# A change to a kernel

A Trainium2 kernel in raw Bass. Each change is traced through the code before it is run; then its result is given, and at the end why.

## The kernel

This version passes the check below. Lines that stand in the diff are not repeated here, as marked.

~~~python
from contextlib import ExitStack
import numpy as np
import concourse.bass as bass
from concourse import mybir
F32 = mybir.dt.float32
F32R = mybir.dt.float32r
I16 = mybir.dt.int16
I32 = mybir.dt.int32
ALU = mybir.AluOpType
ACT = mybir.ActivationFunctionType
P = 128
BATCH = 512
D = 128
TABLES = 26
SLOTS = TABLES + 1
# ... lines 16 to 36 stand in the diff
ROW_PITCH = 40
# ... lines 38 to 77 stand in the diff
        pairs_s = sb("pairs_s", [P, K_TILES, K_PAIRS])
        pairs = sb("pairs", [P, K_TILES, P])
        w_sb = sb("w_sb", [P, W_END])
        w1_sum = sb("w1_sum", [P, HID1])
        col_sb = sb("col_sb", [P, columns.shape[1]])
        h1 = sb("h1", [P, HID1 // P, P])
        h2 = sb("h2", [P, HID2 // P, P])
        table_load = sb("table_load", [1, 2])
        y_row = sb("y_row", [1, BATCH])
        prod = ctx.enter_context(nc.psum_tensor("prod", [P, MATMULS, SLOT_PITCH], F32))
        half_bank = [prod[:, h * MATMULS // 2:(h + 1) * MATMULS // 2, :].rearrange("p j g -> p (j g)")
                     for h in range(2)]
        bank = [ctx.enter_context(nc.psum_tensor(f"bank{i}", [P, 512], F32)) for i in range(6)]
        l1_bank = [bank[0], bank[1]]
        pt_bank = [bank[2], half_bank[0], half_bank[1]]
        y_bank = bank[2]
# ... lines 94 to 119 stand in the diff
        s_ready_act = sem("s_ready_act")
        s_ready_dve = sem("s_ready_dve")
        s_tr = sem("s_tr")
        s_pack = [sem(f"s_pack{g}") for g in range(NG)]
        s_prod = sem("s_prod")
        s_blk = sem("s_blk")
        s_wrap = sem("s_wrap")
        s_pick = [sem(f"s_pick{k}") for k in range(K_TILES)]
        s_ptr = sem("s_ptr")
        s_pair = [sem(f"s_pair{k}") for k in range(K_TILES)]
        s_l1 = sem("s_l1")
        s_h1_act = sem("s_h1_act")
        s_h1_dve = sem("s_h1_dve")
        s_l2 = sem("s_l2")
        s_h2_act = sem("s_h2_act")
        s_h2_dve = sem("s_h2_dve")
        s_l3 = sem("s_l3")
        s_y = sem("s_y")
        s_out = sem("s_out")
        blocks = inter_s[:, 0:SLOTS * ROW_PITCH].rearrange("s (g f) -> s g f", f=ROW_PITCH)
        def part_of(part, slots, r):
            n = n_rows[r] * D
            return part[:, r // 2 % slots, r % 2 * n:(r % 2 + 1) * n]
        def raw(r):
# ... lines 144 to 159 stand in the diff
            return rows.rearrange("s (g f) -> s g f", g=K_ROWS)[:, :, 0:HALF]
        def picked(k):
            return pairs_s[:, k, :].rearrange("s (g f) -> s g f", g=K_ROWS)
        def slots(first, n):
# ... lines 164 to 173 stand in the diff
            return (slots(first, n), known[:, first:first + n, t * P:(t + 1) * P].rearrange(
                "d f (q j) -> d q j f", q=QUADS))
# ... lines 176 to 204 stand in the diff
        @block.gpsimd
        def _(pool):
            nc.gpsimd.memset(ident[:], 0.0).then_inc(s_zero, 1)
            pool.wait_ge(s_zero, 1)
# ... lines 209 to 264 stand in the diff
                    if g >= T_BANKS:
                        pe.wait_ge(s_pack[g - T_BANKS], p + 1)
# ... lines 267 to 279 stand in the diff
                                        weights[:, n * P:(n + 1) * P], x,
                                        start=(weights is w1_sum and n % 2 == 0), stop=last,
                                        skip_group_check=True)
            def dense_part(samples):
                for n in range(HID1 // P):
# ... lines 285 to 292 stand in the diff
            for r in range(SPREAD):
                nc.tensor.matmul(id_bank[r][:], row_of[:, r, :], id_exact[:], start=True, stop=True
# ... lines 295 to 312 stand in the diff
                for i in range(MATMULS):
                    for q in range(QUADS):
                        x = xT[:, i, q, 0:SLOTS]
                        mm = nc.tensor.matmul(prod[SLOT_PITCH * q:SLOT_PITCH * q + SLOTS, i, 0:SLOTS], x, x,
                                              start=True, stop=True)
                mm.then_inc(s_prod, 1)
                turn_next(p, (0, 1))
                for k in range(K_TILES):
                    pe.wait_ge(s_pick[k], p)
                    if k == 0:
                        pe.wait_ge(s_y, p)
                    nc.tensor.transpose(pt_bank[k][0:K_PAIRS, 0:P], pairs_s[:, k, :],
                                        ident[:]).then_inc(s_ptr, 1)
                pe.wait_ge(s_pair[0], p)
                for n in range(HID1 // P):
                    layer1(n, w1_pairs(0), pairs[0:K_PAIRS, 0, :], False)
                for n in range(HID1 // P):
                    for k in range(1, K_TILES):
                        if n == 0:
                            pe.wait_ge(s_pair[k], p)
# ... lines 333 to 339 stand in the diff
                        for c in (2 * half, 2 * half + 1):
                            first = W2 + c * HID2 + m * P
                            mm = nc.tensor.matmul(l2_bank[m][:, 0:P], w_sb[:, first:first + P], h1[:, c, :],
# ... lines 343 to 359 stand in the diff
                                          h2[:, m, :], start=(m == 0), stop=(m == HID2 // P - 1))
                mm.then_inc(s_l3, 1)
        @block.vector
# ... lines 363 to 428 stand in the diff
                if t >= 1:
                    dve.wait_ge(s_pick[1], t)
                for rows in (slice(0, K_ROWS), slice(K_ROWS, SLOTS)):
                    nc.vector.transpose(blocks[:, rows, 0:MATMULS],
                                        prod[:, :, rows].rearrange("p j g -> p g j")).then_inc(s_blk, 1)
                dve.wait_ge(s_blk, 2 * t + 2)
                nc.vector.tensor_copy(blocks[:, SLOTS - HALF:SLOTS, SLOTS:SLOTS + HALF],
                                      blocks[:, SLOTS - HALF:SLOTS, 0:HALF]).then_inc(s_wrap, 1)
                dve.wait_ge(s_wrap, t + 1)
                nc.vector.tensor_copy(picked(2), partners(2)).then_inc(s_pick[2], 1)
                if more:
# ... lines 440 to 448 stand in the diff
                    h = nc.vector.tensor_scalar(h1[:, n, :], l1_bank[1][:, (n - 2) * P:(n - 1) * P],
                                                col_sb[:, B1 + n:B1 + n + 1], 0.0, ALU.add, ALU.max)
                h.then_inc(s_h1_dve, 1)
                if more:
                    pack_group(t + 1, 2)
# ... lines 454 to 518 stand in the diff
                    if k == 0:
                        act.wait_ge(s_blk, 2 * t + 1)
                    else:
                        act.wait_ge(s_wrap, t + 1)
                    nc.scalar.copy(picked(k), partners(k)).then_inc(s_pick[k], 1)
                for k in (0, 1):
                    act.wait_ge(s_ptr, t * K_TILES + k + 1)
# ... lines 526 to 552 stand in the diff
    import concourse.bacc as bacc
    from concourse.bass_utils import run_bass_kernel_spmd
    tables = [np.asarray(inputs[f"tbl_{f}"]) for f in range(TABLES)]
    by_size = sorted(range(TABLES), key=lambda f: tables[f].shape[0])
    small = by_size[:RESIDENT]
    large = sorted(by_size[RESIDENT:])
    feature = [0] + [f + 1 for f in small + large]
    def padded(a, rows):
        return np.pad(a, ((0, rows - a.shape[0]), (0, 0)))
    per_part = {f: -(-tables[f].shape[0] // P) for f in small}
    resident = {f: padded(tables[f], P * per_part[f]) for f in small}
    row_of = {}
    for a in range(SLOTS):
        for b in range(a + 1, SLOTS):
            row_of[a, b] = D + len(row_of)
    order = []
    for g in range(SLOTS):
        for k in range(1, HALF + 1):
            a, b = feature[g], feature[(g + k) % SLOTS]
            order.append(row_of[min(a, b), max(a, b)])
    w1 = np.asarray(inputs["W_top1"])
    w2 = np.asarray(inputs["W_top2"])
    pair_rows = w1[order].reshape(K_TILES, K_PAIRS, HID1)
    ids = np.asarray(inputs["ids"])
    per_tile = ids.reshape(TILES, P, TABLES)
    columns = [np.asarray(inputs[name]).reshape(-1, P).T for name in ("b_top1", "b_top2", "W_top3")]
# ... lines 579 to 591 stand in the diff
        "columns": np.concatenate(columns + row_id, axis=1),
    }
    nc = bacc.Bacc("TRN2", target_bir_lowering=False, num_devices=1)
    sent, aps = {}, {}
    for name, a in arrays.items():
        a = np.ascontiguousarray(a)
# ... lines 598 to 606 stand in the diff
~~~

## The check

Each version is built for the chip and then run in the instruction-level simulator with its race detector on. The run must end, and the outputs must be finite and agree with the reference within bounds. A version can fail by a data race, a semaphore race, a deadlock, NaN or inf, wrong values, a read of memory that it has not written, or a refusal by the build. The simulator fills memory that was never written with NaN and refuses most reads of bytes that still belong to an earlier tile.

## Change 1, to the kernel above

~~~diff
--- before.py
+++ after.py
@@ -16,21 +16,19 @@
 SLOT_PITCH = 32
 HID1, HID2 = 512, 256
 TILES = BATCH // P
-EARLY, LATE = 8, 4
-RESIDENT = EARLY + LATE
+RESIDENT = 11
 GATHERED = TABLES - RESIDENT
-COLUMNS = LATE + GATHERED
-FIRST_SLOT = 1 + EARLY
-FIRST_GROUPS = [(0, 4), (4, 4), (8, 4), (12, 4), (16, 2)]
-LATER_GROUPS = [(4, 4), (8, 4), (12, 3), (15, 2), (17, 1)]
-NG = 5
+FIRST_SLOT = 1 + RESIDENT
+GROUPS = [(0, 4), (4, 4), (8, 4), (12, 3)]
+NG = len(GROUPS)
 T_BANKS = 3
-PAIRS = [(r, r + 1) for r in range(0, RESIDENT, 2)]
-EARLY_PAIRS = EARLY // 2
+PAIRS = [tuple(range(r, min(r + 2, RESIDENT))) for r in range(0, RESIDENT, 2)]
 RAW_PAIRS = 3
 SPLIT_PAIRS = 2
 MASKS = 6
+PIECE = 4
 AHEAD = 3
+ON_ACT = [0, 2, 1, 0, 0, 0]
 QUADS = 4
 MATMULS = P // QUADS
 HALF = (SLOTS - 1) // 2
@@ -38,40 +36,38 @@
 K_ROWS = 9
 K_PAIRS = K_ROWS * HALF
 K_TILES = SLOTS // K_ROWS
-EARLY_GROUPS = [[0], [1], [2, 3], []]
 SPREAD = 6
-MASKS_AHEAD = 3
-WARM_UP, WARM_KEEP = 2, 4
+WARM_UP, WARM_KEEP = 4, 2
 KNOWN_ON_DVE = 6
 B1, B2, W3, ROW_ID = 0, HID1 // P, HID1 // P + HID2 // P, HID1 // P + 2 * (HID2 // P)
 W1D, W1P, W2, W_END = 0, 2 * HID1, (2 + K_TILES) * HID1, (2 + K_TILES) * HID1 + (HID1 // P) * HID2
-def build(nc, dense_t, ids, spread_ids, other_ids, early, late, gathered, weights, columns, out):
-    n_rows = [a.shape[1] // (2 * D) for a in early for _ in range(2)] + [t.shape[0] // P for t in late]
-    assert all(n_rows[a] == n_rows[b] for a, b in PAIRS)
+def build(nc, dense_t, ids, spread_ids, other_ids, resident, gathered, weights, columns, out):
+    n_rows = [a.shape[1] // (len(p) * D) for a, p in zip(resident, PAIRS) for _ in p]
     kinds = sorted(set(n_rows))
     row_id = {n: ROW_ID + sum(kinds[:i]) for i, n in enumerate(kinds)}
     most = max(n_rows)
-    first_step = [sum(n_rows[a] for a, _ in PAIRS[:b]) for b in range(len(PAIRS) + 1)]
-    single = n_rows[0]
-    assert AHEAD <= single and 2 * MASKS > single
-    def masks_to(step):
-        return step + min(step, single)
+    first_step = [sum(n_rows[p[0]] for p in PAIRS[:b]) for b in range(len(PAIRS) + 1)]
+    pieces = n_rows[0] // PIECE
+    assert n_rows[0] == n_rows[1] == pieces * PIECE
+    def made_on_dve(b, k):
+        return first_step[b] + k + 1 - sum(ON_ACT[:b + 1])
     with ExitStack() as ctx:
         def sb(name, shape, dt=F32):
             return ctx.enter_context(nc.sbuf_tensor(name, shape, dt))
         def sem(name):
             return ctx.enter_context(nc.semaphore(name))
         ids_sb = sb("ids_sb", [P, ids.shape[1]], I32)
-        emb = sb("emb", [P, COLUMNS + GATHERED, D])
+        emb = sb("emb", [P, 2 * GATHERED, D])
         ident = sb("ident", [P, P])
         table = sb("table", [P, RAW_PAIRS, 2 * most * D])
         high = sb("high", [P, SPLIT_PAIRS, 2 * most * D], F32R)
         low = sb("low", [P, SPLIT_PAIRS, 2 * most * D], F32R)
         ids_h = sb("ids_h", [P, RESIDENT, BATCH], I16)
         id_rows = sb("id_rows", [SPREAD, BATCH], I16)
-        id_exact = sb("id_exact", [SPREAD, BATCH], F32R)
-        row_of = sb("row_of", [SPREAD, SPREAD, P], F32R)
+        id_exact = sb("id_exact", [P, BATCH], F32R)
+        row_of = sb("row_of", [P, SPREAD, P], F32R)
         mask = sb("mask", [P, MASKS, 2, BATCH], F32R)
+        apart = sb("apart", [P, 2, BATCH], I16)
         known = sb("known", [D, 1 + RESIDENT, BATCH])
         xT = sb("xT", [D, MATMULS, QUADS, SLOT_PITCH])
         inter_s = sb("inter_s", [P, SLOTS * (ROW_PITCH + 1) + 1])
@@ -94,26 +90,33 @@
         t_bank = [bank[3], bank[4], bank[5]]
         l2_bank = half_bank
         id_bank = l1_bank + t_bank + [y_bank]
-        look_banks = [l1_bank, half_bank, l1_bank, half_bank, [t_bank[0], t_bank[2]], half_bank]
+        look_banks = [l1_bank, half_bank] * 3
         s_ids = sem("s_ids")
+        s_warm = sem("s_warm")
         s_spread_ids = sem("s_spread_ids")
         s_other_ids = sem("s_other_ids")
+        s_id_zero = sem("s_id_zero")
         s_id_exact = sem("s_id_exact")
         s_row_of = sem("s_row_of")
         s_spread = sem("s_spread")
         s_ids_h = sem("s_ids_h")
-        s_table = [sem(f"s_table{i}") for i in range(1 + len(PAIRS))]
+        s_ids_h_dve = sem("s_ids_h_dve")
+        s_piece = [sem(f"s_piece{i}") for i in range(2 * pieces)]
+        s_table = {b: sem(f"s_table{b}") for b in range(1, len(PAIRS))}
         s_dense = sem("s_dense")
         s_w = sem("s_w")
         s_col = sem("s_col")
-        s_gather_first = [sem(f"s_gather_first{g}") for g in range(NG)]
         s_gather = [[sem(f"s_gather{i}_{g}") for g in range(NG)] for i in range(2)]
         s_first = sem("s_first")
         s_zero = sem("s_zero")
         s_ident = sem("s_ident")
         s_w1sum = sem("s_w1sum")
         s_mask = sem("s_mask")
+        s_apart = sem("s_apart")
+        s_mask_act = sem("s_mask_act")
         s_used = sem("s_used")
+        s_high_piece = sem("s_high_piece")
+        s_low_piece = sem("s_low_piece")
         s_high = sem("s_high")
         s_low = sem("s_low")
         s_known = sem("s_known")
@@ -144,16 +147,19 @@
             return part_of(table, RAW_PAIRS, r)
         def split(part, r):
             return part_of(part, SPLIT_PAIRS, r)
-        def samples(b):
-            return slice(0 if b < EARLY_PAIRS else P, BATCH)
+        def piece(part, i):
+            n = PIECE * D
+            return part(i % 2)[:, i // 2 * n:(i // 2 + 1) * n]
+        def raw_piece(i):
+            n = PIECE * D
+            first = (i % 2 * n_rows[0] + i // 2 * PIECE) * D
+            return resident[0][:, first:first + n]
         def looked(r):
-            n = BATCH - samples(r // 2).start
-            return look_banks[r // 2][r % 2][:, 0:n]
-        def made(step, b):
-            return mask[:, step % MASKS, :, samples(b)]
-        def made_single(r, k):
-            i = r * single + k
-            return mask[:, i // 2 % MASKS, i % 2, :]
+            return look_banks[r // 2][r % 2][:, 0:BATCH]
+        def made(step):
+            return mask[:, step % MASKS, :, :]
+        def spread_by_act(r):
+            return r + (r == 0)
         def partners(k):
             first = (ROW_PITCH + 1) * K_ROWS * k + 1
             rows = inter_s[:, first:first + K_ROWS * (ROW_PITCH + 1)]
@@ -164,10 +170,8 @@
             return xT[:, :, :, first:first + n].rearrange("d j q f -> d q j f")
         def group_bank(g):
             return t_bank[g % T_BANKS]
-        def groups(t):
-            return LATER_GROUPS if t else FIRST_GROUPS
         def pack(t, g):
-            first, n = groups(t)[g]
+            first, n = GROUPS[g]
             return (slots(FIRST_SLOT + first, n),
                     group_bank(g)[:, 0:n * P].rearrange("d (f q j) -> d q j f", f=n, q=QUADS))
         def pack_known(t, first, n):
@@ -176,29 +180,27 @@
         def pack_looked(r):
             return (slots(1 + r, 1), looked(r)[:, 0:P].rearrange("d (f q j) -> d q j f", f=1, q=QUADS))
         def keep_looked(r):
-            return known[:, 1 + r, samples(r // 2)], looked(r)
+            return known[:, 1 + r, :], looked(r)
         def rows(t, c):
-            return emb[:, c if t % 2 == 0 else COLUMNS - LATE + c, :]
+            return emb[:, t % 2 * GATHERED + c, :]
         def w1_pairs(k):
             return w_sb[0:K_PAIRS, W1P + k * HID1:W1P + (k + 1) * HID1]
         block = ctx.enter_context(nc.Block())
         @block.sync
         def _(sp):
             sp.dma_start(ids_sb[:], ids).then_inc(s_ids, 16)
-            n = single * D
-            for r in range(2):
-                sp.dma_start(raw(r), early[0][:, r * n:(r + 1) * n]).then_inc(s_table[r], 16)
-            for b in range(1, EARLY_PAIRS):
+            for i in range(2 * pieces):
+                sp.dma_start(piece(raw, i), raw_piece(i)).then_inc(s_piece[i], 16)
+            for b in range(1, len(PAIRS)):
                 if b == RAW_PAIRS:
                     sp.dma_start(ids_h[:, SPREAD:, :], other_ids.partition_broadcast(P)).then_inc(s_other_ids, 16)
                     sp.dma_start(known[:, 0, :], dense_t).then_inc(s_dense, 16)
-                    sp.wait_ge(s_low, 2)
-                sp.dma_start(table[:, b % RAW_PAIRS, 0:2 * n_rows[2 * b] * D], early[b]).then_inc(s_table[1 + b], 16)
-            sp.dma_start(w_sb[:], weights).then_inc(s_w, 16)
-            for r in range(EARLY, RESIDENT):
-                sp.wait_ge(s_low, 2 * (r // 2 - RAW_PAIRS) + 2)
-                sp.dma_start(raw(r), late[r - EARLY].rearrange("(p k) d -> p (k d)", p=P)
-                             ).then_inc(s_table[1 + r // 2], 16)
+                    sp.wait_ge(s_low_piece, 2 * pieces)
+                elif b > RAW_PAIRS:
+                    sp.wait_ge(s_low, 2 * (b - RAW_PAIRS))
+                sp.dma_start(table[:, b % RAW_PAIRS, 0:resident[b].shape[1]], resident[b]).then_inc(s_table[b], 16)
+                if b == RAW_PAIRS:
+                    sp.dma_start(w_sb[:], weights).then_inc(s_w, 16)
             sp.wait_ge(s_y, 1 + TILES)
             sp.dma_start(out.rearrange("b o -> o b"), y_row[:]).then_inc(s_out, 16)
             sp.wait_ge(s_out, 16)
@@ -209,56 +211,95 @@
             nc.gpsimd.affine_select(out=ident[:], in_=ident[:], compare_op=ALU.not_equal, fill=1.0, base=0,
                                     pattern=[[-1, P]], channel_multiplier=1).then_inc(s_ident, 1)
             pool.wait_ge(s_ids, 16)
+            def hold(t, i):
+                if (t, i) == (1, 0):
+                    pool.wait_ge(s_used, first_step[2])
+                if (t, i) == (1, 8):
+                    pool.wait_ge(s_used, first_step[3] + 2)
+                if (t, i) == (2, 0):
+                    pool.wait_ge(s_used, first_step[4] + 3)
+                if (t, i) == (2, 6):
+                    pool.wait_ge(s_used, first_step[5] + 3)
+                if (t, i) == (2, 10):
+                    pool.wait_ge(s_prod, 1)
+                if (t, i) == (3, 0):
+                    pool.wait_ge(s_l1, 2)
+                if (t, i) == (3, 4):
+                    pool.wait_ge(s_prod, 2)
+                if (t, i) == (3, 9):
+                    pool.wait_ge(s_l1, 4)
+                if (t, i) == (3, 13):
+                    pool.wait_ge(s_prod, 3)
             for t in range(TILES):
-                column = COLUMNS + (t - 1) * GATHERED - LATE if t else 0
-                for g, (first, n) in enumerate(groups(t)):
+                for g, (first, n) in enumerate(GROUPS):
                     if t >= 2:
-                        turned = [h for h, (c, m) in enumerate(groups(t - 2)) if c < first + n]
-                        pool.wait_ge(s_tr, NG * (t - 2) + turned[-1] + 1)
+                        pool.wait_ge(s_tr, NG * (t - 2) + g + 1)
                     for c in range(first, first + n):
+                        hold(t, c)
+                        i = t * GATHERED + c
                         nc.gpsimd.indirect_dma_start(
                             out=rows(t, c), out_offset=None, in_=gathered[c],
-                            in_offset=bass.IndirectOffsetOnAxis(ap=ids_sb[:, column + c:column + c + 1], axis=0),
-                        ).then_inc(s_gather[t % 2][g] if t else s_gather_first[g], 16)
+                            in_offset=bass.IndirectOffsetOnAxis(ap=ids_sb[:, i:i + 1], axis=0),
+                        ).then_inc(s_gather[t % 2][g], 16)
         @block.tensor
         def _(pe):
+            def upper(r, k):
+                nc.tensor.matmul(looked(r), split(high, r)[:, k * D:(k + 1) * D], made(k)[:, r, :],
+                                 start=(k == 0), stop=False)
+            def lower(r, k):
+                return nc.tensor.matmul(looked(r), split(low, r)[:, k * D:(k + 1) * D], made(k)[:, r, :],
+                                        start=False, stop=(k == n_rows[r] - 1))
             def look_up_first():
-                for r in range(2):
-                    pe.wait_ge(s_high, r + 1)
-                    for k in range(single):
-                        pe.wait_ge(s_mask, r * single + k + 1)
-                        nc.tensor.matmul(looked(r), split(high, r)[:, k * D:(k + 1) * D], made_single(r, k),
-                                         start=(k == 0), stop=False)
-                        if k == AHEAD - 1:
-                            pe.wait_ge(s_low, r + 1)
-                        for i in range(0 if k == AHEAD - 1 else k, k + 1) if k >= AHEAD - 1 else ():
-                            nc.tensor.matmul(looked(r), split(low, r)[:, i * D:(i + 1) * D], made_single(r, i),
-                                             start=False, stop=(i == single - 1)).then_inc(s_used, 1)
+                for i in range(pieces):
+                    first = i * PIECE
+                    ahead = range(first, first + (AHEAD if i == 0 else 1))
+                    for r in PAIRS[0]:
+                        pe.wait_ge(s_high_piece, 2 * i + r + 1)
+                        for k in ahead:
+                            if r == 0:
+                                pe.wait_ge(s_mask, k + 1)
+                            upper(r, k)
+                    for r in PAIRS[0]:
+                        pe.wait_ge(s_low_piece, 2 * i + r + 1)
+                        for k in ahead:
+                            mm = lower(r, k)
+                            if r == 1:
+                                mm.then_inc(s_used, 1)
+                    for k in range(first + len(ahead), first + PIECE):
+                        pe.wait_ge(s_mask, k + 1)
+                        for r in PAIRS[0]:
+                            upper(r, k)
+                        for r in PAIRS[0]:
+                            mm = lower(r, k)
+                        mm.then_inc(s_used, 1)
             def look_up(b):
                 n = n_rows[2 * b]
                 for k in range(n):
                     step = first_step[b] + k
-                    pe.wait_ge(s_mask, masks_to(step + 1))
-                    if k == 0:
-                        pe.wait_ge(s_high, 2 * b + 2)
-                    for r in PAIRS[b]:
-                        for part in (high, low):
-                            if k == 0 and part is low:
-                                pe.wait_ge(s_low, r + 1)
+                    if k < ON_ACT[b]:
+                        pe.wait_ge(s_mask_act, sum(ON_ACT[:b]) + k + 1)
+                    else:
+                        pe.wait_ge(s_mask, made_on_dve(b, k))
+                    for part, s_part in ((high, s_high), (low, s_low)):
+                        for r in PAIRS[b]:
+                            if k == 0:
+                                pe.wait_ge(s_part, r - 1)
                             mm = nc.tensor.matmul(looked(r), split(part, r)[:, k * D:(k + 1) * D],
-                                                  made(step, b)[:, r % 2, :],
+                                                  made(step)[:, r % 2, :],
                                                   start=(k == 0 and part is high),
                                                   stop=(k == n - 1 and part is low))
                     mm.then_inc(s_used, 1)
             def turn(t, g):
-                first, n = groups(t)[g]
+                first, n = GROUPS[g]
                 for i in range(n):
                     mm = nc.tensor.transpose(group_bank(g)[:, i * P:(i + 1) * P], rows(t, first + i), ident[:])
                 mm.then_inc(s_tr, 1)
             def turn_first(g):
                 if g >= T_BANKS:
                     pe.wait_ge(s_pack[g - T_BANKS], 1)
-                pe.wait_ge(s_gather_first[g], 16 * FIRST_GROUPS[g][1])
+                else:
+                    pe.wait_ge(s_ids_h, spread_by_act(id_bank.index(t_bank[g])))
+                pe.wait_ge(s_gather[0][g], 16 * GROUPS[g][1])
                 turn(0, g)
             def turn_next(p, some):
                 def bank_free(g):
@@ -267,13 +308,13 @@
                 with nc.tensor.If(p == 2):
                     for g in some:
                         bank_free(g)
-                        pe.wait_ge(s_gather[0][g], 16 * LATER_GROUPS[g][1])
+                        pe.wait_ge(s_gather[0][g], 32 * GROUPS[g][1])
                         turn(2, g)
                 with nc.tensor.Else():
                     with nc.tensor.If(p < TILES):
                         for g in some:
                             bank_free(g)
-                            pe.wait_ge(s_gather[1][g], (p + 1) * (8 * LATER_GROUPS[g][1]))
+                            pe.wait_ge(s_gather[1][g], (p + 1) * (8 * GROUPS[g][1]))
                             turn(1, g)
             def layer1(n, weights, x, last):
                 return nc.tensor.matmul(l1_bank[n // 2][:, (n % 2) * P:(n % 2 + 1) * P],
@@ -285,8 +326,8 @@
                     layer1(n, w1_sum, known[:, 0, samples], False)
             def keep_busy(n):
                 for _ in range(n):
-                    nc.tensor.matmul(half_bank[1][:, 0:P], ident[:], ident[:], start=True, stop=True)
-            pe.wait_ge(s_ident, 1)
+                    nc.tensor.matmul(half_bank[1][:, 0:P], pairs[:, 0, :], pairs[:, 0, :], start=True, stop=True)
+            pe.wait_ge(s_warm, 1)
             keep_busy(WARM_UP)
             pe.wait_ge(s_row_of, 1)
             pe.wait_ge(s_id_exact, 1)
@@ -295,18 +336,17 @@
                                  ).then_inc(s_spread, 1)
             keep_busy(WARM_KEEP)
             look_up_first()
-            pe.wait_ge(s_ids_h, SPREAD)
-            for b in range(EARLY_PAIRS):
+            pe.wait_ge(s_ident, 1)
+            for b in range(1, len(PAIRS)):
+                if b <= NG:
+                    turn_first(b - 1)
                 if b >= 2:
                     pe.wait_ge(s_known, 2 * b - 2)
-                if b >= 1:
-                    look_up(b)
-                for g in EARLY_GROUPS[b]:
-                    turn_first(g)
-            pe.wait_ge(s_known, 6)
+                look_up(b)
+            pe.wait_ge(s_known, 2 * len(PAIRS) - 2)
+            pe.wait_ge(s_ids_h, spread_by_act(SPREAD - 1))
             pe.wait_ge(s_w1sum, 1)
             dense_part(slice(0, P))
-            turn_first(NG - 1)
             with nc.tensor.Fori(1, TILES + 1) as p:
                 pe.wait_ge(s_ready_act, p)
                 pe.wait_ge(s_ready_dve, p)
@@ -333,7 +373,7 @@
                         mm = layer1(n, w1_pairs(k), pairs[0:K_PAIRS, k, :], k == K_TILES - 1)
                     if n % 2:
                         mm.then_inc(s_l1, 1)
-                turn_next(p, (2, 3))
+                turn_next(p, (2,))
                 for half in range(2):
                     pe.wait_ge((s_h1_act, s_h1_dve)[half], p)
                     for m in range(HID2 // P):
@@ -343,17 +383,9 @@
                                                   start=(c == 0), stop=(c == HID1 // P - 1))
                         if half == 1:
                             mm.then_inc(s_l2, 1)
+                turn_next(p, (3,))
                 with nc.tensor.If(p < TILES):
                     dense_part(bass.ds((p % TILES) * P, P))
-                turn_next(p, (4,))
-                with nc.tensor.If(p == 1):
-                    pe.wait_ge(s_pack[2], 2)
-                    pe.wait_ge(s_pack[3], 2)
-                    pe.wait_ge(s_h2_act, 1)
-                    pe.wait_ge(s_h2_dve, 1)
-                    for b in range(EARLY_PAIRS, len(PAIRS)):
-                        look_up(b)
-                    pe.wait_ge(s_known, 8)
                 for m in range(HID2 // P):
                     pe.wait_ge((s_h2_act, s_h2_dve)[m], p)
                     mm = nc.tensor.matmul(y_bank[0:1, 0:P], col_sb[:, W3 + m:W3 + m + 1],
@@ -363,66 +395,64 @@
         def _(dve):
             def pack_group(t, g):
                 dve.wait_ge(s_tr, t * NG + g + 1)
-                nc.vector.tensor_copy(*pack(t, g)).then_inc(s_ready_dve if g == 4 and t != 1 else s_pack[g], 1)
-            def mask_first(r, k):
-                i = r * single + k
-                if i >= 2 * MASKS:
-                    dve.wait_ge(s_used, i - 2 * MASKS + 1)
-                row = row_id[single] + k
-                nc.vector.tensor_scalar(made_single(r, k), ids_h[:, r, :], col_sb[:, row:row + 1], None,
-                                        ALU.is_equal).then_inc(s_mask, 1)
+                nc.vector.tensor_copy(*pack(t, g)).then_inc(s_ready_dve if g == 2 else s_pack[g], 1)
             def make_mask(b, k):
                 step = first_step[b] + k
                 if step >= MASKS:
-                    dve.wait_ge(s_used, masks_to(step - MASKS + 1))
-                row = row_id[n_rows[2 * b]] + k
-                nc.vector.tensor_scalar(made(step, b), ids_h[:, 2 * b:2 * b + 2, samples(b)],
-                                        col_sb[:, row:row + 1], None, ALU.is_equal).then_inc(s_mask, 1)
+                    dve.wait_ge(s_used, step - MASKS + 1)
+                row, n = row_id[n_rows[2 * b]] + k, len(PAIRS[b])
+                nc.vector.tensor_scalar(made(step)[:, 0:n, :], ids_h[:, 2 * b:2 * b + n, :], col_sb[:, row:row + 1], None,
+                                        ALU.is_equal).then_inc(s_mask, 1)
             def lower_part(r):
                 b = r // 2
                 if b >= SPLIT_PAIRS:
-                    dve.wait_ge(s_used, masks_to(first_step[b - SPLIT_PAIRS + 1]))
-                dve.wait_ge(s_high, r + 1)
+                    dve.wait_ge(s_used, first_step[b - SPLIT_PAIRS + 1])
+                dve.wait_ge(s_high, r - 1)
                 nc.vector.tensor_tensor(split(low, r), raw(r), split(high, r).bitcast(F32),
                                         ALU.subtract).then_inc(s_low, 1)
-            def take_and_keep_last(b):
-                dve.wait_ge(s_used, masks_to(first_step[b + 1]))
-                nc.vector.tensor_copy(*pack_looked(2 * b))
-                kept = nc.vector.tensor_copy(*keep_looked(2 * b))
-                if b >= EARLY_PAIRS:
-                    kept.then_inc(s_ready_dve, 1)
+            def lower_pieces(i):
+                for j in (2 * i, 2 * i + 1):
+                    dve.wait_ge(s_high_piece, j + 1)
+                    nc.vector.tensor_tensor(piece(lambda r: split(low, r), j), piece(raw, j),
+                                            piece(lambda r: split(high, r), j).bitcast(F32),
+                                            ALU.subtract).then_inc(s_low_piece, 1)
+            nc.vector.memset(pairs[:, 0, :], 1.0).then_inc(s_warm, 1)
             nc.vector.memset(table_load[:], 0.0).then_inc(s_first, 1)
+            nc.vector.memset(id_exact[:].bitcast(F32), 0.0).then_inc(s_id_zero, 1)
             dve.wait_ge(s_ident, 1)
-            nc.vector.tensor_copy(row_of[:], ident[0:SPREAD, 0:SPREAD].unsqueeze(2).to_broadcast([SPREAD, SPREAD, P])
+            nc.vector.tensor_copy(row_of[:], ident[:, 0:SPREAD].unsqueeze(2).to_broadcast([P, SPREAD, P])
                                   ).then_inc(s_row_of, 1)
             dve.wait_ge(s_spread_ids, 16)
-            nc.vector.tensor_copy(id_exact[:], id_rows[:]).then_inc(s_id_exact, 1)
+            dve.wait_ge(s_id_zero, 1)
+            nc.vector.tensor_copy(id_exact[0:SPREAD, :], id_rows[:]).then_inc(s_id_exact, 1)
+            dve.wait_ge(s_spread, 2)
+            nc.vector.tensor_copy(ids_h[:, 1, :], id_bank[1][:]).then_inc(s_ids_h_dve, 1)
             dve.wait_ge(s_col, 16)
-            for r in range(2):
-                dve.wait_ge(s_ids_h, r + 1)
-                for k in range(single):
-                    mask_first(r, k)
-                    if k == AHEAD - 1:
-                        lower_part(r)
-            for b in range(1, EARLY_PAIRS):
-                if 2 * b < SPREAD:
-                    dve.wait_ge(s_ids_h, 2 * b + 2)
+            dve.wait_ge(s_ids_h, 1)
+            dve.wait_ge(s_ids_h_dve, 1)
+            for k in range(AHEAD):
+                make_mask(0, k)
+            lower_pieces(0)
+            make_mask(0, AHEAD)
+            lower_pieces(1)
+            for k in range(AHEAD + 1, n_rows[0]):
+                make_mask(0, k)
+            for b in range(1, len(PAIRS)):
+                if PAIRS[b][-1] < SPREAD:
+                    dve.wait_ge(s_ids_h, spread_by_act(PAIRS[b][-1]))
                 else:
                     dve.wait_ge(s_other_ids, 16)
+                if b == RAW_PAIRS:
                     dve.wait_ge(s_w, 16)
                     nc.vector.tensor_tensor(w1_sum[:], w_sb[:, W1D:W1D + HID1], w_sb[:, W1D + HID1:W1D + 2 * HID1],
                                             ALU.add).then_inc(s_w1sum, 1)
-                for k in range(n_rows[2 * b]):
+                for r in PAIRS[b]:
+                    lower_part(r)
+                for k in range(ON_ACT[b], n_rows[2 * b]):
                     make_mask(b, k)
-                    if k in (0, 1):
-                        lower_part(2 * b + k)
-            late_masks = [(b, k) for b in range(EARLY_PAIRS, len(PAIRS)) for k in range(n_rows[2 * b])]
-            lower_part(EARLY)
-            lower_part(EARLY + 1)
-            for b, k in late_masks[:MASKS_AHEAD]:
-                make_mask(b, k)
-            take_and_keep_last(EARLY_PAIRS - 1)
-            pack_group(0, 4)
+            dve.wait_ge(s_used, first_step[-1])
+            nc.vector.tensor_copy(*pack_looked(RESIDENT - 1))
+            nc.vector.tensor_copy(*keep_looked(RESIDENT - 1)).then_inc(s_ready_dve, 1)
             for t in range(TILES):
                 more = t + 1 < TILES
                 dve.wait_ge(s_prod, t + 1)
@@ -440,9 +470,9 @@
                     pack_group(t + 1, 0)
                 dve.wait_ge(s_ptr, t * K_TILES + 3)
                 nc.vector.tensor_copy(pairs[0:K_PAIRS, 2, :], pt_bank[2][0:K_PAIRS, 0:P]).then_inc(s_pair[2], 1)
-                if t == 0:
-                    lower_part(EARLY + 2)
-                elif more:
+                if more:
+                    if t == 0:
+                        dve.wait_ge(s_known, 2 * len(PAIRS) - 2)
                     nc.vector.tensor_copy(*pack_known(t + 1, 0, KNOWN_ON_DVE))
                 dve.wait_ge(s_l1, t * 2 + 2)
                 for n in (2, 3):
@@ -454,65 +484,72 @@
                 dve.wait_ge(s_l2, t * 2 + 2)
                 nc.vector.tensor_scalar(h2[:, 1, :], l2_bank[1][:, 0:P], col_sb[:, B2 + 1:B2 + 2], 0.0,
                                         ALU.add, ALU.max).then_inc(s_h2_dve, 1)
-                if more:
-                    pack_group(t + 1, 4)
-                if t == 0:
-                    for i, (b, k) in enumerate(late_masks[MASKS_AHEAD:]):
-                        make_mask(b, k)
-                        if i == 2:
-                            lower_part(EARLY + 3)
-                    take_and_keep_last(len(PAIRS) - 1)
         @block.scalar
         def _(act):
             def pack_group(t, g):
                 act.wait_ge(s_tr, t * NG + g + 1)
-                nc.scalar.copy(*pack(t, g)).then_inc(s_ready_act if g == 3 and t >= 2 else s_pack[g], 1)
+                nc.scalar.copy(*pack(t, g)).then_inc(s_ready_act if g == 3 and t else s_pack[g], 1)
             def keep(b):
-                act.wait_ge(s_used, masks_to(first_step[b + 1]))
+                act.wait_ge(s_used, first_step[b + 1])
                 for r in PAIRS[b]:
                     nc.scalar.copy(*keep_looked(r)).then_inc(s_known, 1)
-            def take_and_keep_last(b):
-                act.wait_ge(s_used, masks_to(first_step[b + 1]))
-                nc.scalar.copy(*pack_looked(2 * b + 1))
-                nc.scalar.copy(*keep_looked(2 * b + 1)).then_inc(s_ready_act, 1)
             def upper_parts(b):
                 if b >= SPLIT_PAIRS:
-                    act.wait_ge(s_used, masks_to(first_step[b - SPLIT_PAIRS + 1]))
+                    act.wait_ge(s_used, first_step[b - SPLIT_PAIRS + 1])
+                act.wait_ge(s_table[b], 16)
                 for r in PAIRS[b]:
-                    if b == 0:
-                        act.wait_ge(s_table[r], 16)
-                    else:
-                        act.wait_ge(s_table[1 + b], 16 if b < EARLY_PAIRS else 32)
                     nc.scalar.copy(split(high, r), raw(r)).then_inc(s_high, 1)
-            def spread_row(r):
+            def upper_pieces():
+                for j in range(2 * pieces):
+                    act.wait_ge(s_piece[j], 16)
+                    nc.scalar.copy(piece(lambda r: split(high, r), j), piece(raw, j)).then_inc(s_high_piece, 1)
+            def make_mask(b, k):
+                if PAIRS[b][-1] < SPREAD:
+                    act.wait_ge(s_ids_h, spread_by_act(PAIRS[b][-1]))
+                else:
+                    act.wait_ge(s_other_ids, 16)
+                step = first_step[b] + k
+                made_here = sum(ON_ACT[:b]) + k
+                act.wait_ge(s_used, step - MASKS + 1)
+                if made_here:
+                    act.wait_ge(s_mask_act, made_here)
+                row = row_id[n_rows[2 * b]] + k
+                nc.scalar.activation(apart[:], ids_h[:, 2 * b:2 * b + 2, :], ACT.Abs,
+                                     bias=col_sb[:, row:row + 1], scale=-1.0).then_inc(s_apart, 1)
+                act.wait_ge(s_apart, made_here + 1)
+                nc.scalar.activation(made(step), apart[:], ACT.Relu, bias=1.0, scale=-1.0
+                                     ).then_inc(s_mask_act, 1)
+            def bring_ids(r):
                 act.wait_ge(s_spread, r + 1)
                 nc.scalar.copy(ids_h[:, r, :], id_bank[r][:]).then_inc(s_ids_h, 1)
+            act.dma_start(id_rows[:], spread_ids).then_inc(s_spread_ids, 16)
             act.dma_start(col_sb[:], columns).then_inc(s_col, 16)
-            act.dma_start(id_rows[:], spread_ids).then_inc(s_spread_ids, 16)
             act.wait_ge(s_first, 1)
             nc.scalar.activation(table_load[0:1, 1:2], table_load[0:1, 0:1], ACT.Relu).then_inc(s_y, 1)
             act.wait_ge(s_col, 16)
-            for r in range(2):
-                spread_row(r)
-            upper_parts(0)
-            for r in range(2, SPREAD):
-                spread_row(r)
+            bring_ids(0)
+            upper_pieces()
+            bring_ids(2)
+            bring_ids(3)
+            make_mask(1, 0)
             upper_parts(1)
+            make_mask(1, 1)
+            bring_ids(4)
+            bring_ids(5)
             keep(0)
             upper_parts(2)
             pack_group(0, 0)
-            keep(1)
-            upper_parts(3)
-            pack_group(0, 1)
-            keep(2)
-            upper_parts(4)
-            pack_group(0, 2)
-            pack_group(0, 3)
+            make_mask(2, 0)
+            for b in range(1, len(PAIRS) - 2):
+                keep(b)
+                upper_parts(b + 2)
+                pack_group(0, b)
             act.wait_ge(s_dense, 16)
-            act.wait_ge(s_known, 6)
-            nc.scalar.copy(*pack_known(0, 0, 1 + EARLY - 2))
-            take_and_keep_last(EARLY_PAIRS - 1)
-            upper_parts(5)
+            act.wait_ge(s_known, 8)
+            nc.scalar.copy(*pack_known(0, 0, 9))
+            keep(4)
+            act.wait_ge(s_known, 10)
+            nc.scalar.copy(*pack_known(0, 9, 2)).then_inc(s_ready_act, 1)
             for t in range(TILES):
                 more = t + 1 < TILES
                 for k in (0, 1):
@@ -526,27 +563,19 @@
                     nc.scalar.copy(pairs[0:K_PAIRS, k, :], pt_bank[k][0:K_PAIRS, 0:P]).then_inc(s_pair[k], 1)
                 if more:
                     pack_group(t + 1, 1)
-                if t == 0:
-                    act.wait_ge(s_ready_dve, 1)
-                    nc.scalar.copy(*pack_known(1, 0, EARLY - 2))
-                elif more:
+                    if t == 0:
+                        act.wait_ge(s_ready_dve, 1)
                     nc.scalar.copy(*pack_known(t + 1, KNOWN_ON_DVE, 1 + RESIDENT - KNOWN_ON_DVE))
                 act.wait_ge(s_l1, t * 2 + 1)
                 for n in (0, 1):
                     h = nc.scalar.activation(h1[:, n, :], l1_bank[0][:, n * P:(n + 1) * P], ACT.Relu,
                                              bias=col_sb[:, B1 + n:B1 + n + 1])
                 h.then_inc(s_h1_act, 1)
-                if more:
-                    pack_group(t + 1, 3)
                 act.wait_ge(s_l2, t * 2 + 1)
                 nc.scalar.activation(h2[:, 0, :], l2_bank[0][:, 0:P], ACT.Relu,
                                      bias=col_sb[:, B2:B2 + 1]).then_inc(s_h2_act, 1)
-                if t == 0:
-                    nc.scalar.copy(*pack_known(1, EARLY - 2, 3))
-                    keep(EARLY_PAIRS)
-                    act.wait_ge(s_known, 8)
-                    nc.scalar.copy(*pack_known(1, 1 + EARLY, LATE - 2))
-                    take_and_keep_last(len(PAIRS) - 1)
+                if more:
+                    pack_group(t + 1, 3)
                 act.wait_ge(s_l3, t + 1)
                 nc.scalar.copy(y_row[0:1, t * P:(t + 1) * P], y_bank[0:1, 0:P]).then_inc(s_y, 1)
 def kernel(**inputs):
@@ -579,13 +608,11 @@
     row_id = [np.arange(P * n, dtype=np.float32).reshape(P, n) for n in sorted(set(per_part.values()))]
     arrays = {
         "dense_t": np.asarray(inputs["r_dense_features"]).T,
-        "ids": np.concatenate([per_tile[0][:, small[EARLY:] + large]] + [per_tile[t][:, large] for t in range(1, TILES)],
-                              axis=1),
+        "ids": np.concatenate([per_tile[t][:, large] for t in range(TILES)], axis=1),
         "spread_ids": ids[:, small[:SPREAD]].T.astype(np.int16),
         "other_ids": ids[:, small[SPREAD:]].T.astype(np.int16),
-        **{f"early{b}": np.concatenate([resident[f].reshape(P, -1) for f in small[2 * b:2 * b + 2]], axis=1)
-           for b in range(EARLY_PAIRS)},
-        **{f"late{i}": resident[f] for i, f in enumerate(small[EARLY:])},
+        **{f"resident{b}": np.concatenate([resident[small[r]].reshape(P, -1) for r in pair], axis=1)
+           for b, pair in enumerate(PAIRS)},
         **{f"tbl_{f}": tables[f] for f in large},
         "weights": np.concatenate([w1[:D], w1[w1.shape[0] - D:]] + [padded(k, P) for k in pair_rows]
                                   + list(w2.reshape(-1, P, HID2)), axis=1),
@@ -598,9 +625,8 @@
         sent[f"in_{name}"] = a
         aps[name] = nc.dram_tensor(f"in_{name}", a.shape, mybir.dt.from_np(a.dtype), kind="ExternalInput").ap()
     out = nc.dram_tensor("out_y", (BATCH, 1), F32, kind="ExternalOutput").ap()
-    late = [aps[f"late{i}"] for i in range(LATE)]
     build(nc, aps["dense_t"], aps["ids"], aps["spread_ids"], aps["other_ids"],
-          [aps[f"early{b}"] for b in range(EARLY_PAIRS)], late, late + [aps[f"tbl_{f}"] for f in large],
+          [aps[f"resident{b}"] for b in range(len(PAIRS))], [aps[f"tbl_{f}"] for f in large],
           aps["weights"], aps["columns"], out)
     r = run_bass_kernel_spmd(nc, [sent], core_ids=[0])
     return r.results[0]["out_y"]
~~~

### Trace

**Step 1. Hunks in order.**
- Constants: `RESIDENT = 11`, 15 gathered tables, four `GROUPS`, `PAIRS` ending in `(10,)`, `PIECE = 4`, `ON_ACT`.
- `build` head: one `resident` list, `made_on_dve`; `emb` 30 columns, `id_exact`/`row_of` on 128 partitions, new `apart`, `known` 12 rows.
- Banks and semaphores: `look_banks = [l1_bank, half_bank] * 3`; new `s_warm`, `s_id_zero`, `s_ids_h_dve`, `s_piece`, `s_apart`, `s_mask_act`, `s_high_piece`, `s_low_piece`.
- Helpers: `piece`, `raw_piece`, `made`, `spread_by_act`, `rows`.
- sync: piecewise load of pair 0. gpsimd: `hold` throttle, four groups.
- tensor: new `look_up_first`, `look_up`, `turn_first`; the p==1 late look-ups vanish.
- vector and scalar: masks shared between both engines, pieces, re-divided packs.
- host: arrays renamed and regrouped.

**Step 2. Space.** `apart` adds 2*512*2 = 2048 B. `known` loses 2048, `ids_h` 1024, `emb` two columns of 512 B. `id_exact` and `row_of` reserved their bytes on all partitions already. The total shrinks.

**Step 3. Pieces.** The old assertion `2 * MASKS > single` bounds n_rows[0] below 12, and DVE's two `lower_pieces` calls suit pieces = 2, so n_rows[0] = 8. For j = 0..3, `piece` takes r = j%2 and column block j//2 of 512, and `raw_piece` uses the same layout. ACT counts `s_high_piece` 1..4; PE asks `2 * i + r + 1`: 1, 2, then 3, 4. DVE gives `s_low_piece` equally. Does table slot 0 get overwritten early? SP waits `s_low_piece` 4 before pair 3, and each low piece waited for its high copy, so both readers are finished.

**Step 4. First look-up and id banks.** Pair 0 uses bank0 and bank1, which hold spread ids 0 and 1. Are they read out first? PE waits `s_mask` 1, and DVE reaches its first mask only after `s_ids_h` 1 (ACT, bank0) and `s_ids_h_dve` 1 (its own bank1 copy). ACT's order is r = 0, 2, 3, 4, 5, counts 1..5, which equals `spread_by_act`. `turn_first(0..2)` wait 2, 3, 4 for bank3, bank4, bank5; the wait for 5 before the loop frees bank2.

**Step 5. Masks.** DVE makes steps 0..7 for pair 0, then pair 1 from k=2 and pair 2 from k=1. `made_on_dve(1,2)` = 8+2+1-2 = 9, the ninth DVE mask. For (2,1) it is first_step[2]+2-3 = first_step[2]-1, and DVE has made first_step[2]-2 earlier plus this one: equal. Later pairs subtract 3 throughout. Each slot step%6 is rewritten after `s_used` step-5, on both engines; `s_used` rises once per step on PE's last matmul, and matmuls complete in program order. ACT's first is step 8, wanting 3.

`apart` is reused: the second ACT mask waits `s_mask_act` 1 and the third 2, so the reader is done; `s_apart` 1, 2, 3 orders each read. The value is relu(1-|row-id|), exact for integers that fit int16. The Trainium skill gives the affine as one fused multiply-add before the function, so scale -1 with the row as bias gives row-id.

**Step 6. Can the queues block on each other?** ACT: bring 0, pieces, bring 2 and 3, mask (1,0) (used 3), upper(1), mask (1,1) (used 4), bring 4 and 5, keep(0) (used 8). PE reaches used 8 on DVE masks alone, and DVE's step 6 needs used 1. PE then needs gather group 0, which has no hold. ACT `pack_group(0,0)` follows that turn; mask (2,0) needs first_step[2]-5, supplied from pair 1's DVE masks, whose `lower_part` waits `s_high` 1 and 2 from upper(1). For b = 1..3, keep(b), upper(b+2) and pack(0,b) need look_up(b) and turn b, and PE performs turn b before look_up(b+1). `s_known` waits 2, 4, 6, 8 before pairs 2..5 match keep(0..3). SP needs `s_low` 2 and 4 for pairs 4 and 5, from pairs 1 and 2. No cycle.

**Step 7. Bank turnover.** Pair 5 writes only half_bank[0]; DVE reads it after used first_step[6], then raises `s_ready_dve` 1, which PE awaits before `prod`. `dense_part` writes bank0/1 after `s_known` 10, so keep(4) has read them. Group 3 shares bank3 with group 0: PE waits `s_pack[0]` p+1, raised by ACT once and then by DVE. Group 0 of the next tile overwrites group 3 only after `s_ready_act` p, since ACT's pack of group 3 is its last increment; for tile 0 that increment sits on the later `pack_known(0, 9, 2)` in ACT's queue, which the Trainium skill calls strict FIFO. Groups 1 and 2 are similarly covered.

**Step 8. xT and known.** Slots 0..8 and 9..10 come from ACT, 11 from DVE, 12..26 from groups: 27 in all. DVE's tile-1 read of `known` awaits 10, and ACT had awaited `s_dense` before that increment, so row 0 has landed too. ACT's rows 6..11 include r=10 from DVE, guarded by `s_ready_dve` 1.

**Step 9. Gathers and holds.** Tile t uses columns t%2*15+c. Tile 2 group g waits `s_tr` g+1, tile 3 waits 4+g+1. PE's waits: tile 1 is 16n, tile 2 is 32n, tile 3 is 4*8n = 32n. Later increments cannot arrive before the earlier turn. Does a hold block its own consumer? (2,10) needs `s_prod` 1, using tile 0. (3,9) needs `s_l1` 4, reached in p=2 with tile 2 fully issued. (3,13) needs `s_prod` 3, before tile 3 is turned. None blocks.

**Step 10. Removed p==1 block.** Its waits on `s_pack` and h2 served only late look-ups. `prod` still follows the l3 waits on both h2 semaphores, so half_bank is drained. `dense_part` follows both h1 waits.

**Step 11. First writes.** `keep_busy` reads `pairs[:, 0, :]` after the memset's `s_warm`. `id_exact` rows 6..127 are zeroed, and the row copy waits `s_id_zero`. ident gives zero in `row_of` there as well, so the products are finite. The memset passes through a F32 bitcast of a F32R tensor; whether the builder minds the unrounded producer is not stated by the Trainium skill. The immediate `bias=1.0` is likewise a form to be accepted by the builder; the skill allows immediate bias.

**Step 12. Weighing.** No data, count or bank fault emerged. The riskiest new access is ACT's write into the shared mask ring, closed by `act.wait_ge(s_used, step - MASKS + 1)` and the `s_mask_act` wait on PE. The remaining doubt is builder acceptance of the bitcast memset. The forecast is that it passes.

Verdict before the run: it passes the check (chance of passing: 83 in 100).

### Result

The version passed the check. It also gave the right result on a Trainium2 chip.

## Why change 1 passed

A near version failed with a data race:

~~~text
PsumBankConflict: PSUM bank conflict (core 0): Activation READ(prod) and the earlier DVE READ(prod) both use PSUM bank 0, partitions 0-31, and nothing orders them: the earlier instruction is DVE instruction #70 and engine Activation is only synchronized with DVE instructions through #69.
Prior Instruction I-1009 : DVE TensorCopy wait:S[s_used]>=52 out=[dt.float32@xT_set+11:[[4096, 128], [32, 4], [128, 32]]] in=[dt.float32@prod_set:[[1024, 128], [1, 128]]]  update:S[s_ready_dve]++1
Current Instruction I-1174 : ACT TensorCopy wait:S[s_used]>=52 out=[dt.float32@known_set+5632:[[6144, 128], [1, 512]]] in=[dt.float32@prod_set:[[1024, 128], [1, 512]]]  update:S[s_ready_act]++1
~~~

From that version to this one:

~~~diff
--- before.py
+++ after.py
@@ -452,5 +452,6 @@
                     make_mask(b, k)
             dve.wait_ge(s_used, first_step[-1])
-            nc.vector.tensor_copy(*pack_looked(RESIDENT - 1)).then_inc(s_ready_dve, 1)
+            nc.vector.tensor_copy(*pack_looked(RESIDENT - 1))
+            nc.vector.tensor_copy(*keep_looked(RESIDENT - 1)).then_inc(s_ready_dve, 1)
             for t in range(TILES):
                 more = t + 1 < TILES
@@ -472,5 +473,5 @@
                 if more:
                     if t == 0:
-                        dve.wait_ge(s_ready_act, 1)
+                        dve.wait_ge(s_known, 2 * len(PAIRS) - 2)
                     nc.vector.tensor_copy(*pack_known(t + 1, 0, KNOWN_ON_DVE))
                 dve.wait_ge(s_l1, t * 2 + 2)
@@ -549,7 +550,5 @@
             keep(4)
             act.wait_ge(s_known, 10)
-            nc.scalar.copy(*pack_known(0, 9, 2))
-            act.wait_ge(s_used, first_step[-1])
-            nc.scalar.copy(*keep_looked(RESIDENT - 1)).then_inc(s_ready_act, 1)
+            nc.scalar.copy(*pack_known(0, 9, 2)).then_inc(s_ready_act, 1)
             for t in range(TILES):
                 more = t + 1 < TILES
@@ -566,5 +565,5 @@
                     pack_group(t + 1, 1)
                     if t == 0:
-                        act.wait_ge(s_ready_act, 1)
+                        act.wait_ge(s_ready_dve, 1)
                     nc.scalar.copy(*pack_known(t + 1, KNOWN_ON_DVE, 1 + RESIDENT - KNOWN_ON_DVE))
                 act.wait_ge(s_l1, t * 2 + 1)
~~~

The place most easily broken is the end of the last look-up. With 11 resident tables the last pair holds only table 10, so its result lies in `half_bank[0]`. That is the first 16 × 32 fp32 columns of `prod`, 2048 B, one PSUM bank. Two copies must empty it: `pack_looked(RESIDENT - 1)` and `keep_looked(RESIDENT - 1)`.

The near version put the first on DVE and the second on ACT, both released by `s_used` at 52. Its message names exactly these reads, I-1009 (128 columns) and I-1174 (512 columns), in bank 0, partitions 0-31, with nothing between them. The message supplies the rule, and the Trainium skill's PSUM page agrees: two engines on one bank and quadrant at once collide, read against read included.

Here both copies stand on DVE, one after the other, and `.then_inc(s_ready_dve, 1)` sits on the second. PE awaits `s_ready_dve` before it writes `prod`. The readers of `known` moved too: ACT, which packs row 11, waits `s_ready_dve` 1; DVE, which packs rows 0 to 5, waits `s_known` 10.

The earlier kernel's `take_and_keep_last` read table `2 * b` on DVE and `2 * b + 1` on ACT. Those lie in two different banks, so no such pair arose.

The trace in hindsight. The forecast was right. Step 7 decided it: DVE reads `half_bank[0]` and then raises `s_ready_dve`. Step 8 added the `s_ready_dve` guard on row 11. The trace reached the line but not its point: it checked DVE's reads against PE's writes and did not ask whether ACT reads that bank at the same time, which is the near version's fault. Step 12 named the mask ring as the riskiest access instead. Step 11's doubts about the memset through `bitcast(F32)` and the immediate `bias=1.0` are settled by the pass: the build accepts both, and the chip run gave the right result. Step 3's value of 8 for `n_rows[0]` was inferred, since the table sizes are not printed. Step 7's "similarly covered" for groups 1 and 2 is brief but holds: the printed body of `bank_free` waits only for `g >= T_BANKS`, so these banks rest on the `s_ready_act` and `s_ready_dve` waits at the top of each `p`, which follow or sit on their packs.

To carry over. When a change leaves a single result in a PSUM bank that two copies must empty, check that both copies run on one engine or that a semaphore orders them: two reads by different engines already conflict.
